# A change to a kernel

A Trainium2 kernel in raw Bass. Each change is traced through the code before it is run; then its result is given, and at the end why.

## The inputs

The reference program's inputs, by name, type and shape:

~~~text
x: float32 [16, 64, 512]
ctx_4096: float32 [16, 64, 512]
mask_BxSxS2_ff0: float32 [16, 64, 64]
g_xattn: float32 [2]
g_ffn: float32 [2]
L0_xattn_Wq: float32 [64, 64]
L0_xattn_bq: float32 [64]
L0_xattn_Wk: float32 [64, 64]
L0_xattn_bk: float32 [64]
L0_xattn_Wv: float32 [64, 64]
L0_xattn_bv: float32 [64]
L0_xattn_Wo: float32 [64, 64]
L0_xattn_bo: float32 [64]
L0_ffn_W_base: float32 [512, 512]
L0_ffn_b_base: float32 [512]
L0_ffn_W_router: float32 [8, 512]
L0_ffn_lora_A: float32 [8, 16, 512]
L0_ffn_lora_B: float32 [8, 512, 16]
L1_xattn_wq: float32 [512, 4096]
L1_xattn_wk: float32 [512, 1024]
L1_xattn_wv: float32 [512, 1024]
L1_xattn_wo: float32 [4096, 512]
L1_ffn_gate_qweight: int32 [64, 1376]
L1_ffn_gate_scales: float32 [4, 1376]
L1_ffn_gate_qzeros: int32 [4, 172]
L1_ffn_gate_g_idx: int32 [512]
L1_ffn_up_qweight: int32 [64, 1376]
L1_ffn_up_scales: float32 [4, 1376]
L1_ffn_up_qzeros: int32 [4, 172]
L1_ffn_up_g_idx: int32 [512]
L1_ffn_down_qweight: int32 [172, 512]
L1_ffn_down_scales: float32 [10, 512]
L1_ffn_down_qzeros: int32 [10, 64]
L1_ffn_down_g_idx: int32 [1376]
~~~

## The kernel

This version passes the check below. Parts that the changes do not touch are left out, as marked.

~~~python
from contextlib import ExitStack
import numpy as np
import concourse.bass as bass
from concourse import mybir
F32 = mybir.dt.float32
F32R = mybir.dt.float32r
I32 = mybir.dt.int32
U32 = mybir.dt.uint32
BF16 = mybir.dt.bfloat16
ALU = mybir.AluOpType
ACT = mybir.ActivationFunctionType
AX = mybir.AxisListType
P = 128
B, C, D = 16, 64, 512
TOK = B * C
NT = TOK // P
BT = P // C
DC = D // P
HALF = 512
NHALF = TOK // HALF
TPH = HALF // P
# ... lines 22 to 25 left out
BH = BT * LH
WG = P // BH
GW = 4
NE, RANK = 8, 16
# ... lines 30 to 35 stand in the diff
MATS = (("gate", D, INTER, GK), ("up", D, INTER, GK), ("down", INTER, D, GD))
ROW0 = (0, D, 2 * D)
COL0 = (0, INTER, 2 * INTER)
def inner(t):
    return min(P, INTER - P * t)
def carve(buf, *parts):
    views, at = {}, 0
    for name, length in parts:
        views[name] = buf[:, at:at + length]
        at += length
    assert at <= buf.shape[1]
    return views
def build_program(nc, a, out):
    with ExitStack() as top:
        def sbuf(ctx, name, shape, dt=F32):
            return ctx.enter_context(nc.sbuf_tensor(name, shape, dt))
        ps = top.enter_context(nc.psum_tensor("ps", [P, 8, 512], F32))
        x = sbuf(top, "x", [P, NT, D])
        ident = sbuf(top, "ident", [P, P])
# ... lines 55 to 61 left out
        g["piece_landed"] = [top.enter_context(nc.semaphore(f"piece_landed{i}")) for i in range(2)]
# ... lines 63 to 70 left out
        g["idx_landed"] = [top.enter_context(nc.semaphore(f"idx_landed{i}")) for i in range(2)]
        for name in ("high_ready", "low_ready", "lora_landed", "cleared", "scales_landed", "scales_step", "rest_ready", "parts_ready",
                     "rows_ready"):
            g[name] = top.enter_context(nc.semaphore(name))
        g["onehot"] = sbuf(top, "onehot", [P, 2 * D + INTER], BF16)
        g["rows"] = sbuf(top, "rows", [P, 2 * INTER + D], BF16)
# ... lines 77 to 87 stand in the diff
            g["wb_raw"] = views["wb_raw"].rearrange("p (c n) -> p c n", c=DC)
            g["la_raw"] = views["la_raw"].rearrange("p (c n) -> p c n", c=DC)
            for name in ("lb", "bb", "srow", "rest"):
                g[name] = views[name]
            g["gi"] = [views[name].bitcast(I32) for name in ("gi", "srow")]
            g["zq"] = [views[name].bitcast(I32) for name in ("zq0", "zq1")]
# ... lines 94 to 101 left out
        with ExitStack() as last:
            for name in ("xh", "xl"):
                g[name] = sbuf(last, name + "4", [P, DC, TOK], F32R)
            g["h"] = sbuf(last, "h", [P, NTI, TOK])
            g["wd"] = sbuf(last, "wd", [P, NTI, D])
            for name, cols in (("hh", TOK), ("hl", TOK), ("wdh", D), ("wdl", D)):
# ... lines 108 to 156 stand in the diff
    stats, mv, veps, rstd, mhalf = g["stats"], g["mv"], g["veps"], g["rstd"], g["mhalf"]
    with ExitStack() as ctx:
        def sb(name, shape, dt=F32):
            return ctx.enter_context(nc.sbuf_tensor(name, shape, dt))
        def sem(name):
            return ctx.enter_context(nc.semaphore(name))
        ctxt = sb("ctxt", [P, NT, D])
        w4 = sb("w4", [P, 4, P])
        bias = sb("bias", [P, 4])
# ... lines 166 to 170 left out
        xn = sb("xn", [P, 2, D])
# ... lines 172 to 176 left out
        mx = sb("mx", [P, D // P, BH])
        att = sb("att", [P, D // P, WIN, BH])
        sm = sb("sm", [P, D // P, BH])
        rs = sb("rs", [P, D // P, BH])
# ... lines 181 to 205 left out
        shifted = sem("shifted")
        exp_ready = sem("exp_ready")
# ... lines 208 to 218 left out
        S = [ps[:, 0, :], ps[:, 1, :]]
# ... lines 220 to 235 left out
        def _(sp):
# ... lines 237 to 239 left out
            sp.dma_start(w4[:, :, :], a["W4"].rearrange("p (j c) -> p j c", j=4)).then_inc(w4_landed, 16)
            sp.dma_start(ctxt[:, 0, :], cr[0:P, :]).then_inc(ctx_landed[0], 16)
# ... lines 242 to 248 stand in the diff
            for m in range(3):
                load_scales(sp, a, g, m)
            load_groups(sp, a, g, 1)
        @block.gpsimd
        def _(pool):
# ... lines 254 to 265 left out
            for s in range(NT + 1):
# ... lines 267 to 276 left out
                if s >= 1:
                    i = s - 1
                    for w in range(0, WIN // 2, 2):
# ... lines 280 to 282 left out
                        pool.tensor_tensor(r2[:, w:w + 2, :], r[:, w:w + 2, :], r[:, WIN // 2 + w:WIN // 2 + w + 2, :],
                                           ALU.add).then_inc(rsum_ready, 1)
            row_scales(pool, g, st)
        @block.scalar
        def _(act):
            act.dma_start(bias[:, :], a["bias"]).then_inc(small_landed, 16)
            act.dma_start(graw[:, :], a["gates"].partition_broadcast(P)).then_inc(small_landed, 16)
            act.dma_start(sel[:, :, :], a["sel"].rearrange("p (a b) -> p a b", a=2)).then_inc(tables_landed, 16)
            act.dma_start(ident[:, :], a["ident"]).then_inc(tables_landed, 16)
# ... lines 292 to 295 left out
            act.activation(gbo[:, :], bias[:, 3:4], ACT.Copy, scale=gate[:, 0:1]).then_inc(gate_ready, 1)
            act.wait_ge(pad_zeroed, 2)
            def project(i):
                act.wait_ge(qkv_done, 3 * i + 1)
                if i >= 2:
                    act.wait_ge(prod_ready, (PARTS - 1) * (i - 1))
                    act.wait_ge(last_prod_ready, i - 1)
                act.activation(q[:, i % 2, :], M, ACT.Identity, bias=bias[:, 0:1]).then_inc(qkv_ready, 1)
                act.wait_ge(qkv_done, 3 * i + 2)
                act.activation(kpad[:, i % 2, PAD_L:PAD_L + D], RING[0], ACT.Identity, bias=bias[:, 1:2])\
                   .then_inc(qkv_ready, 1)
                act.wait_ge(qkv_done, 3 * i + 3)
                if i >= 3:
                    act.wait_ge(r_ready, WIN * (i - 2))
                act.activation(vpad[:, i % 3, PAD_L:PAD_L + D], RING[1], ACT.Identity, bias=bias[:, 2:3])\
                   .then_inc(qkv_ready, 1)
            def output(i):
# ... lines 313 to 315 left out
                act.activation(o[:, :], M, ACT.Identity, bias=gbo[:, 0:1], scale=gate[:, 0:1]).then_inc(o_ready, 1)
# ... lines 317 to 413 left out
        def _(pe):
            pe.wait_ge(w4_landed, 16)
            def project(i):
                pe.wait_ge(xn_ready, i + 1)
                if i >= 3:
                    pe.wait_ge(o_ready, i - 2)
                pe.matmul(M, w4[:, 0, :], xn[:, i % 2, :], start=True, stop=True).then_inc(qkv_done, 1)
                pe.wait_ge(ctx_landed[i], 16)
                if i >= 3:
                    pe.wait_ge(r_ready, WIN * (i - 2))
                for j in (1, 2):
                    pe.matmul(RING[j - 1], w4[:, j, :], ctxt[:, i, :], start=True, stop=True).then_inc(qkv_done, 1)
            def reduce_heads(i, part):
# ... lines 427 to 432 left out
                for u in (2 * part, 2 * part + 1):
                    dst = S[u // 4][32 * (u % 4):32 * (u % 4) + 32, :]
# ... lines 435 to 506 left out
        last = dve.bn_aggr(g["mv"][:, i, :], g["stats"][:, i, :])
# ... lines 508 to 523 left out
        last = pe.transpose(g["ps"][:, banks[i % len(banks)], c * P:(c + 1) * P], xn[:, i % 2, c * P:(c + 1) * P], g["ident"][:, :])
# ... lines 525 to 548 left out
def three_passes(pe, dst, lhs, rhs, chunks, first=True, final=True):
    for c in range(chunks):
        (lh, ll), (rh, rl) = lhs(c), rhs(c)
        pe.matmul(dst, lh, rh, start=(first and c == 0), stop=False)
        pe.matmul(dst, lh, rl, start=False, stop=False)
        last = pe.matmul(dst, ll, rh, start=False, stop=(final and c == chunks - 1))
    return last
def lora_loads(sp, a, g):
    er = NE * RANK
    landed = g["lora_landed"]
# ... lines 559 to 575 left out
def scales_scalar(act, g, m, k):
    ncols = MATS[m][2]
    rows, rest, cols = g["rows"], g["rest"], slice(COL0[m], COL0[m] + ncols)
# ... lines 579 to 588 left out
def scales_pool(pool, g, m, k):
    ncols = MATS[m][2]
    cols = slice(COL0[m], COL0[m] + ncols)
    before = (g["srow"] if k == 0 else g["rest"])[0:96, 0:ncols]
    pool.wait_ge(g["scales_step"], 3 * m + (1 if k == 0 else 3))
    pool.tensor_tensor(g["rest"][0:96, 0:ncols], before, g["rows"][0:96, cols], ALU.subtract).then_inc(g["rest_ready"], 1)
def load_groups(sp, a, g, m):
    name, k, ncols, groups = MATS[m]
    landed = g["idx_landed"][m % 2]
# ... lines 598 to 605 left out
def routed_lora(nc, a, g):
    ps, x, ident, gate = g["ps"], g["x"], g["ident"], g["gate"]
    ER = NE * RANK
    with ExitStack() as ctx:
        def sb(name, shape, dt=F32):
            return ctx.enter_context(nc.sbuf_tensor(name, shape, dt))
        def sem(name):
            return ctx.enter_context(nc.semaphore("b_" + name))
        xn = sb("b_xn", [P, 2, D])
# ... lines 615 to 665 left out
        def _(sp):
            cT = a["ctxT"].rearrange("(c p) t -> p c t", p=P)
            for u in range(DC * NHALF):
                c, h = u % DC, u // DC
                if u >= 2:
                    sp.wait_ge(cl_ready, u - 1)
                if u == 2:
# ... lines 673 to 678 stand in the diff
            pool.wait_ge(g["lora_landed"], 16 * LORA_LOADS)
            pool.wait_ge(wh_ready, 1)
            pool.tensor_tensor(lal[:, :, :], la_raw[:, :, :], lah[:, :, :].bitcast(F32), ALU.subtract).then_inc(wl_ready, 1)
            pool.wait_ge(wh_ready, 2)
            pool.tensor_tensor(wbl[:, :, :], wb_raw[:, :, :], wbh[:, :, :].bitcast(F32), ALU.subtract).then_inc(wl_ready, 1)
            pool.wait_ge(gb_ready, 1)
            for i in range(NT):
                pool.wait_ge(n["xn_ready"], i + 1)
                pool.tensor_tensor(x[:, i, :], x[:, i, :], gb[:, :], ALU.add).then_inc(xb_ready, 1)
            for u in range(DC * NHALF):
                c, h = u % DC, u // DC
# ... lines 690 to 696 stand in the diff
        def _(act):
            act.wait_ge(g["lora_landed"], 16 * LORA_LOADS)
            act.activation(lah[:, :, :], la_raw[:, :, :], ACT.Copy).then_inc(wh_ready, 1)
            norm_scalar(act, g, n, XT)
            act.activation(wbh[:, :, :], wb_raw[:, :, :], ACT.Copy).then_inc(wh_ready, 1)
            act.activation(gb[:, :], bb[:, :], ACT.Copy, scale=gate[:, 2:3]).then_inc(gb_ready, 1)
            for h in range(NHALF):
                act.wait_ge(small_done, h + 1)
                act.activation(lgT[:, h * HALF:(h + 1) * HALF], ps[0:NE, SMALL[h], :], ACT.Copy).then_inc(small_ready, 1)
            for h in range(NHALF):
                act.wait_ge(small_done, NHALF + h + 1)
                act.activation(hT[:, h * HALF:(h + 1) * HALF], ps[:, SMALL[h], :], ACT.Copy).then_inc(small_ready, 1)
            act.wait_ge(diff_ready, 1)
            act.activation(e2[:, :], dl[:, :], ACT.Exp).then_inc(e2_ready, 1)
            for u in range(DC * NHALF):
# ... lines 712 to 718 stand in the diff
            norm_vector(dve, g, n, xn, XT)
            chain = [0]
# ... lines 721 to 747 left out
                    dve.tensor_scalar(g["rows"][z, COL0[m]:COL0[m] + ncols], gi[z, 0:ncols], 1.0, None, ALU.add)\
# ... lines 749 to 760 left out
            dve.tensor_tensor(dl[:, :], top8[:, :, 1], top8[:, :, 0], ALU.subtract).then_inc(diff_ready, 1)
# ... lines 762 to 780 left out
            dve.wait_ge(small_ready, 2 * NHALF)
# ... lines 782 to 802 left out
        def _(pe):
            norm_tensor(pe, g, n, xn, XT)
            pe.wait_ge(wl_ready, 1)
            def small(part, h):
                cols = slice(ER, ER + NE) if part == 0 else slice(0, ER)
                t = slice(h * HALF, (h + 1) * HALF)
                if part == 0:
                    pe.wait_ge(n["xl_ready"], TPH * (h + 1))
                else:
                    pe.wait_ge(small_ready, h + 1)
                three_passes(pe, ps[0:cols.stop - cols.start, SMALL[h], :], lambda c: (lah[:, c, cols], lal[:, c, cols]),
                             lambda c: (g["xh"][:, c, t], g["xl"][:, c, t]), DC).then_inc(small_done, 1)
# ... lines 815 to 817 left out
            pe.wait_ge(small_ready, NHALF)
# ... lines 819 to 828 left out
            def experts(i):
# ... lines 830 to 832 left out
                pe.transpose(ps[:, WX, 0:P], wx[:, i % 2, :], ident[:, :]).then_inc(wxT_done, 1)
# ... lines 834 to 841 left out
                experts(i)
def rotary_attention(nc, a, g):
# ... lines 844 to 866 stand in the diff
        def sb(name, shape, dt=F32):
            return ctx.enter_context(nc.sbuf_tensor(name, shape, dt))
        def sem(name):
            return ctx.enter_context(nc.semaphore("c_" + name))
        ch, cl = g["ch"], g["cl"]
        cs = sb("cs", [P, 2, C])
        woh = g["woh"] = sb("woh", [P, 2, GRP, D], F32R)
# ... lines 874 to 895 stand in the diff
        vproj_done = sem("vproj_done")
        vT_ready = sem("vT_ready")
        vtr_done = sem("vtr_done")
# ... lines 899 to 910 stand in the diff
        oh_ready, ol_ready = sem("oh_ready"), sem("ol_ready")
# ... lines 912 to 937 stand in the diff
                r = NROT * sl + p
                h = sl % NHALF
# ... lines 940 to 955 stand in the diff
                    due = piece_due(c, last)
# ... lines 957 to 966 stand in the diff
            with pool.Fori(0, PAIRS - 1) as b:
                steps(b, False)
            steps(PAIRS - 1, True)
            row_scales(pool, g, st)
# ... lines 971 to 980 stand in the diff
            def values_out(b, sl):
# ... lines 982 to 1014 stand in the diff
                if due:
                    piece, db, odd = due
# ... lines 1017 to 1024 stand in the diff
            for i in range(TPH, NT):
                norm_high(act, g, n, XT, i)
            values(0, 0)
            high_piece(act, g, 0, 0, O01)
            high_piece(act, g, 0, 0, O23)
# ... lines 1030 to 1037 left out
        def _(dve):
            def rotary(b, sl, p):
                r = NROT * sl + p
                count = NROT * SLOTS2 * b + r
                bank = ps[:, PROJ[BANK_OF[p]], :].rearrange("p (b t) -> p b t", t=C)
                dve.wait_ge(proj_done, count + 1)
                if r >= 2:
                    dve.wait_ge(rope_ready, count - 1)
                A = ra[:, r % 2, :].rearrange("p (b t) -> p b t", t=C)
                R_ = rb[:, r % 2, :].rearrange("p (b t) -> p b t", t=C)
                nb = HALF // C
                hd = DK // 2
                dve.tensor_tensor(A, bank, cs[:, 0, :].unsqueeze(1).broadcast_to([P, nb, C]), ALU.mult)
# ... lines 1051 to 1096 stand in the diff
                dve.scalar_tensor_tensor(x[:, i, :], ps[:, WO[c % 2], :], gate[:, 1:2], x[:, i, :], ALU.mult, ALU.add)\
                   .then_inc(x_ready, 1)
# ... lines 1099 to 1101 left out
            def step(b, c, last=False):
                sl, j = c // TPH, c % TPH
                early = last and c >= STEPS2 - TPH
                if tile_exists(c - 3, last) and not (last and c > STEPS2 - TPH):
                    low_out(b, c - 3)
# ... lines 1107 to 1132 stand in the diff
            for p in range(1, NROT):
# ... lines 1134 to 1140 stand in the diff
                for c in BODY:
                    step(b, c)
            for c in BODY:
                step(PAIRS - 1, c, last=True)
            row_variances(dve, g, st)
        @block.tensor
# ... lines 1147 to 1170 stand in the diff
                last.then_inc(proj_done, 1)
            def project_v(b, sl):
# ... lines 1173 to 1221 stand in the diff
                three_passes(pe, ps[:, WO[c % 2], :],
                             lambda h: (oh[:, c % 2, h * P:(h + 1) * P], ol[:, c % 2, h * P:(h + 1) * P]),
                             lambda h: (woh[:, head % 2, h, :], wol[:, head % 2, h, :]), GRP).then_inc(wo_done, 1)
# ... lines 1225 to 1244 stand in the diff
            norm_turn(pe, g, n, xn, XT, 0)
            norm_turn(pe, g, n, xn, XT, 1)
            norm_turn(pe, g, n, xn, XT, 2)
            norm_turn(pe, g, n, xn, XT, 3)
            project_v(0, 0)
            norm_turn(pe, g, n, xn, XT, 4)
            norm_turn(pe, g, n, xn, XT, 5)
            pe.wait_ge(n["xl_ready"], TPH)
# ... lines 1253 to 1268 left out
def load_unit(sp, a, g, u):
# ... lines 1270 to 1276 left out
    if m < 2:
        for c in range(DC):
            src = bass.AP(q.tensor, q.offset + rows_packed * c * ncols + P * t, [[ncols, rows_packed], [0, PACK], [1, w]])
            sp.dma_start(g["qraw"][:, u % 2, c * P:c * P + w], src).then_inc(g["q_landed"][u % 2], 16)
    else:
        src = bass.AP(q.tensor, q.offset + rows_packed * t * ncols, [[ncols, w // PACK], [0, PACK], [1, ncols]])
        sp.dma_start(g["qraw"][0:w, u % 2, :], src).then_inc(g["q_landed"][u % 2], 16)
def gate_up(nc, a, g):
    ps, x, ident, gate, h, wd = g["ps"], g["x"], g["ident"], g["gate"], g["h"], g["wd"]
    onehot, rows = g["onehot"], g["rows"]
    with ExitStack() as ctx:
        def sb(name, shape, dt=F32):
            return ctx.enter_context(nc.sbuf_tensor(name, shape, dt))
        def sem(name):
            return ctx.enter_context(nc.semaphore("d_" + name))
        xn = sb("d_xn", [P, 2, D])
# ... lines 1293 to 1308 left out
        Z, SC = (0, 1), (2, 3)
# ... lines 1310 to 1318 left out
        def landed(u):
# ... lines 1320 to 1361 left out
        def _(dve):
# ... lines 1363 to 1367 left out
            def unpack(u):
# ... lines 1369 to 1375 left out
                if m == 2:
                    dst = wd[0:inner(t), t, :]
                else:
                    if t >= 1:
                        dve.wait_ge(wl_ready, 2 * (t - 1) + m + 1)
                    dst = unit_view(wf[:, m, :], t, m)
# ... lines 1382 to 1407 left out
        def _(pe):
            def zeros_and_scales(u):
# ... lines 1410 to 1412 left out
                pieces = [(ROW0[m] + c * P, P, COL0[m] + t * P, c * P, inner(t)) for c in range(DC)]
                if m == 2:
                    pieces = [(ROW0[m] + t * P, inner(t), COL0[m], 0, D)]
# ... lines 1416 to 1466 left out
def down(nc, a, g, out):
    ps, x, gate, h, wd = g["ps"], g["x"], g["gate"], g["h"], g["wd"]
    with ExitStack() as ctx:
        def sb(name, shape, dt=F32):
            return ctx.enter_context(nc.sbuf_tensor(name, shape, dt))
        def sem(name):
            return ctx.enter_context(nc.semaphore("e_" + name))
# ... lines 1474 to 1482 left out
        def _(sp):
            rows = out.rearrange("b s d -> (b s) d")
# ... lines 1485 to 1507 left out
        def _(pe):
            for t in range(NTI):
# ... lines 1510 to 1512 left out
                for i in range(NT):
                    tok = slice(i * P, (i + 1) * P)
                    last = three_passes(pe, ps[:, i, :], lambda c: (hh[0:w, t % 2, tok], hl[0:w, t % 2, tok]),
                                        lambda c: (wdh[0:w, t % 2, :], wdl[0:w, t % 2, :]), 1,
                                        first=(t == 0), final=(t == NTI - 1))
# ... lines 1518 to 1568 left out
        for part in ("qweight", "scales", "qzeros", "g_idx"):
# ... lines 1570 to 1580 left out
~~~

## The check

Each version is built for the chip and then run in the instruction-level simulator with its race detector on. The run must end, and the outputs must be finite and agree with the reference within bounds. A version can fail by a data race, a semaphore race, a deadlock, NaN or inf, wrong values, a read of memory that it has not written, or a refusal by the build. The simulator fills memory that was never written with NaN and refuses most reads of bytes that still belong to an earlier tile. The race detector takes semaphore waits and drains, with what follows from them, as order. Queue order serves between TensorE's matmuls and transposes, except in the row-tile case below; on another engine it does not order a compute instruction's write after an earlier compute instruction's read, whatever the distance. It also counts as data races, when nothing orders them, two engines on one PSUM bank and 32-partition quadrant, reads included; two matmuls from different row tiles of one tiling mode into one bank and quadrant; and two Pool instructions in which different Q7 cores both read or both write the same 16 partitions, the cores being counted from each operand's start partition. A wait on an engine's compute instruction covers its earlier compute instructions. Most reads of SBUF or PSUM bytes last written under another tensor's name are refused, padding included.

## Change 1, to the kernel above

~~~diff
--- before.py
+++ after.py
@@ -30,6 +30,7 @@
 LORA_SCALE = 32.0 / 16.0
 NQ, NKV, DK = 32, 8, 128
 GRP = NQ // NKV
+PIECES = 6
 INTER, PACK, BITS = 1376, 8, 4
 NTI = -(-INTER // P)
 GK, GD = D // 128, INTER // 128
@@ -77,11 +78,10 @@
         with ExitStack() as first:
             g["stage"] = sbuf(first, "stage", [P, 2, 2 * D])
             shared = sbuf(first, "shared", [P, 8 * TOK])
-            views = carve(shared, ("qT", GRP * TOK), ("kT", TOK), ("vT", HALF), ("mask", NT * C), ("ra", 2 * HALF), ("rb", 2 * HALF))
-            g["qT"] = views["qT"].rearrange("p (h t) -> p h t", h=GRP)
+            views = carve(shared, ("qT", GRP * TOK), ("kT", TOK), ("vT", HALF), ("ra", 2 * HALF), ("rb", 2 * HALF))
+            g["qT"] = views["qT"].rearrange("p (i b h t) -> p i b h t", i=NT, b=BT, h=GRP)
             g["kT"] = views["kT"]
             g["vT"] = views["vT"]
-            g["mask"] = views["mask"].rearrange("p (i k) -> p i k", i=NT)
             g["ra"], g["rb"] = (views[name].rearrange("p (b t) -> p b t", b=2) for name in ("ra", "rb"))
             views = carve(shared, ("wb_raw", DC * D), ("la_raw", DC * (NE * RANK + NE)), ("lb", D), ("bb", D), ("gi", INTER),
                           ("srow", INTER), ("rest", INTER), ("zq0", INTER // PACK), ("zq1", INTER // PACK))
@@ -108,49 +108,45 @@
                 g[name] = sbuf(last, name, [P, 2, cols], F32R)
             gate_up(nc, a, g)
             down(nc, a, g, out)
-KV, Q01, Q23, O01, O23 = range(5)
+WK, Q01, Q23, WV, O01, O23 = range(PIECES)
 def piece_number(pair, odd, piece):
-    return 10 * pair + 5 * odd + piece
-def stage_view(g, odd, piece):
-    buf = g["stage"][:, (5 * odd + piece) % 2, :]
-    if piece == KV:
-        return buf.rearrange("p (j c n) -> p j c n", j=2, c=DC)
+    return PIECES * (2 * pair + odd) + piece
+def stage_view(g, piece):
+    buf = g["stage"][:, piece % 2, :]
+    if piece in (WK, WV):
+        return buf[:, 0:DC * DK].rearrange("p (c n) -> p c n", c=DC)
     if piece in (Q01, Q23):
         return buf.rearrange("p (c n) -> p c n", c=DC)
     return buf.rearrange("p (h n) -> p h n", h=2)
 def piece_view(g, odd, piece, part):
-    if piece == KV:
-        return g["wkv" + part][:, :, :, :]
+    if piece in (WK, WV):
+        return g["wkv" + part][:, 0 if piece == WK else 1, :, :]
     if piece in (Q01, Q23):
-        half = piece - Q01
+        half = 0 if piece == Q01 else 1
         return g["wq" + part][:, :, half * 2 * DK:(half + 1) * 2 * DK]
     half = piece - O01
     return g["wo" + part][:, odd, 2 * half:2 * half + 2, :]
 def load_piece(sp, a, g, pair, odd, piece, first=False):
     if not first:
         sp.wait_ge(g["low_ready"], piece_number(pair, odd, piece) - 1)
-    dst = stage_view(g, odd, piece)
-    landed = g["piece_landed"][(5 * odd + piece) % 2]
+    dst = stage_view(g, piece)
+    landed = g["piece_landed"][piece % 2]
     kv, w = 2 * pair + odd, 2 * DK
-    if piece == KV:
-        for j, name in enumerate(("wk", "wv")):
-            src = a[name].rearrange("(c p) n -> p c n", p=P)[:, :, bass.ds(kv * DK, DK)]
-            sp.dma_start(dst[:, j, :, :], src).then_inc(landed, 16)
+    if piece in (WK, WV):
+        src = a["wk" if piece == WK else "wv"].rearrange("(c p) n -> p c n", p=P)[:, :, bass.ds(kv * DK, DK)]
     elif piece in (Q01, Q23):
-        src = a["wq"].rearrange("(c p) n -> p c n", p=P)[:, :, bass.ds((2 * kv + piece - Q01) * w, w)]
-        sp.dma_start(dst, src).then_inc(landed, 16)
+        src = a["wq"].rearrange("(c p) n -> p c n", p=P)[:, :, bass.ds((2 * kv + (0 if piece == Q01 else 1)) * w, w)]
     else:
         src = a["wo"][bass.ds((2 * kv + piece - O01) * w, w), :].rearrange("(h p) n -> p h n", p=P)
-        sp.dma_start(dst, src).then_inc(landed, 16)
+    sp.dma_start(dst, src).then_inc(landed, 16)
 def landed_count(pair, odd, piece):
-    n = 5 * odd + piece
-    return 96 * pair + 16 * sum(2 if k % 5 == KV else 1 for k in range(n % 2, n + 1, 2))
+    return 16 * (PIECES // 2 * (2 * pair + odd) + piece // 2 + 1)
 def high_piece(act, g, pair, odd, piece):
-    act.wait_ge(g["piece_landed"][(5 * odd + piece) % 2], landed_count(pair, odd, piece))
-    act.activation(piece_view(g, odd, piece, "h"), stage_view(g, odd, piece), ACT.Copy).then_inc(g["high_ready"], 1)
+    act.wait_ge(g["piece_landed"][piece % 2], landed_count(pair, odd, piece))
+    act.activation(piece_view(g, odd, piece, "h"), stage_view(g, piece), ACT.Copy).then_inc(g["high_ready"], 1)
 def low_piece(pool, g, pair, odd, piece):
     pool.wait_ge(g["high_ready"], piece_number(pair, odd, piece) + 1)
-    pool.tensor_tensor(piece_view(g, odd, piece, "l"), stage_view(g, odd, piece),
+    pool.tensor_tensor(piece_view(g, odd, piece, "l"), stage_view(g, piece),
                        piece_view(g, odd, piece, "h").bitcast(F32), ALU.subtract).then_inc(g["low_ready"], 1)
 def windowed_attention(nc, a, g):
     ps, x, ident, gate = g["ps"], g["x"], g["ident"], g["gate"]
@@ -242,7 +238,7 @@
             for i in range(1, NT):
                 sp.dma_start(x[:, i, :], xr[i * P:(i + 1) * P, :]).then_inc(x_landed[i], 16)
                 sp.dma_start(ctxt[:, i, :], cr[i * P:(i + 1) * P, :]).then_inc(ctx_landed[i], 16)
-            load_piece(sp, a, g, 0, 0, KV, first=True)
+            load_piece(sp, a, g, 0, 0, WK, first=True)
             load_piece(sp, a, g, 0, 0, Q01, first=True)
             lora_loads(sp, a, g)
             load_groups(sp, a, g, 0)
@@ -673,6 +669,7 @@
                     load_groups(sp, a, g, 2)
                 sp.dma_start(c_raw[:, u % 2, :], cT[:, c, h * HALF:(h + 1) * HALF]).then_inc(c_landed[u % 2], 16)
             load_piece(sp, a, g, 0, 0, Q23)
+            load_piece(sp, a, g, 0, 0, WV)
             load_piece(sp, a, g, 0, 0, O01)
         @block.gpsimd
         def _(pool):
@@ -690,7 +687,7 @@
                 t = slice(h * HALF, (h + 1) * HALF)
                 pool.wait_ge(ch_ready, u + 1)
                 pool.tensor_tensor(cl[:, c, t], c_raw[:, u % 2, :], ch[:, c, t].bitcast(F32), ALU.subtract).then_inc(cl_ready, 1)
-            for piece in (KV, Q01, Q23):
+            for piece in (WK, Q01, Q23, WV):
                 low_piece(pool, g, 0, 0, piece)
             row_scales(pool, g, st)
         @block.scalar
@@ -712,7 +709,7 @@
                 c, h = u % DC, u // DC
                 act.wait_ge(c_landed[u % 2], 16 * (u // 2 + 1))
                 act.activation(ch[:, c, h * HALF:(h + 1) * HALF], c_raw[:, u % 2, :], ACT.Copy).then_inc(ch_ready, 1)
-            for piece in (KV, Q01, Q23):
+            for piece in (WK, Q01, Q23, WV):
                 high_piece(act, g, 0, 0, piece)
         @block.vector
         def _(dve):
@@ -844,23 +841,27 @@
     ps, x, ident, gate = g["ps"], g["x"], g["ident"], g["gate"]
     wqh, wql, wkvh, wkvl = g["wqh"], g["wql"], g["wkvh"], g["wkvl"]
     SCALE = float(np.float32(1.0) / np.sqrt(np.float32(DK)))
-    SLOTS = NKV * NHALF
-    STEPS = SLOTS * TPH
     NROT = 1 + GRP
-    PIECE_OF = {(0, 1): KV, (0, 2): Q01, (1, 0): Q23, (1, 1): O01, (1, 2): O23}
+    HP = GRP // 2
+    GROUPS = HP * BT
+    PACK2 = 2 * C
+    KEYS = GROUPS * C
     PAIRS, SLOTS2, STEPS2 = NKV // 2, 2 * NHALF, 2 * NHALF * TPH
     HEAD = 5
     BODY = range(HEAD, HEAD + STEPS2)
+    PIECE_AT = {1: WK, 2: Q01, 3: Q23, 4: WV, 5: O01, 6: O23}
+    ROTARY_OF = {0: (0, 1), 1: (2, 3), 2: (4,), 3: ()}
+    BANK_OF = (0, 1, 0, 1, 0)
     def projecting(c, last):
         return not (last and c // TPH + 1 >= SLOTS2)
     def tile_exists(c, last):
         return c >= 0 and not (last and c >= STEPS2)
     def piece_due(c, last):
-        sl = c // TPH
-        if last and sl // NHALF + 1 >= 2:
+        nxt = c // NT + 1
+        piece = PIECE_AT.get(c % NT)
+        if piece is None or (last and nxt >= 2):
             return None
-        piece = PIECE_OF.get((sl % NHALF, c % TPH))
-        return None if piece is None else (piece, (sl // NHALF + 1) // 2, (sl // NHALF + 1) % 2)
+        return piece, nxt // 2, nxt % 2
     def step_number(b, c):
         return STEPS2 * b + c
     with ExitStack() as ctx:
@@ -874,22 +875,21 @@
         wol = g["wol"] = sb("wol", [P, 2, GRP, D], F32R)
         vh = sb("vh", [P, NT, DK], F32R)
         vl = sb("vl", [P, NT, DK], F32R)
-        s = sb("s", [P, 2, GRP, C])
-        mx = sb("c_mx", [P, GRP])
-        sm = sb("c_sm", [P, GRP])
-        rs = sb("c_rs", [P, 2, GRP])
-        bd = sb("bd", [P, 2, GRP, P])
-        ah = sb("ah", [P, GRP * P], F32R)
-        al = sb("al", [P, GRP * P], F32R)
+        mask = sb("mask", [P, NT, BT * C])
+        xn = sb("c_xn", [P, 2, D])
+        s, pr = (xn[:, j, :].rearrange("p (b k) -> p b k", b=2) for j in range(2))
+        mn = sb("c_mn", [P, 2, GROUPS])
+        sm = sb("c_sm", [P, 2, GROUPS])
+        rs = sb("c_rs", [P, 2, GROUPS])
+        ah = sb("ah", [P, KEYS], F32R)
+        al = sb("al", [P, KEYS], F32R)
         oh = sb("oh", [P, 2, GRP * P], F32R)
         ol = sb("ol", [P, 2, GRP * P], F32R)
-        xn = bd[:, :, :, :].rearrange("p b h k -> p b (h k)")
         n = norm_sems(sem, "n")
         st = stat_sems(sem)
         low_ready = g["low_ready"]
-        qT, kT, vT, mask, ra, rb = (g[name] for name in ("qT", "kT", "vT", "mask", "ra", "rb"))
+        qT, kT, vT, ra, rb = (g[name] for name in ("qT", "kT", "vT", "ra", "rb"))
         loaded = sem("loaded")
-        bd_zeroed = sem("bd_zeroed")
         proj_done = sem("proj_done")
         rope_a = sem("rope_a")
         rope_ready = sem("rope_ready")
@@ -899,12 +899,10 @@
         vh_ready, vl_ready = sem("vh_ready"), sem("vl_ready")
         sc_done = sem("sc_done")
         masked = sem("masked")
-        max_ready = sem("max_ready")
-        shifted = sem("shifted")
+        min_ready = sem("min_ready")
         exp_ready = sem("exp_ready")
-        sum_ready = sem("sum_ready")
         rs_ready = sem("rs_ready")
-        bd_ready = sem("bd_ready")
+        pr_ready = sem("pr_ready")
         aT_done = sem("aT_done")
         ah_ready, al_ready = sem("ah_ready"), sem("al_ready")
         pv_done = sem("pv_done")
@@ -912,26 +910,31 @@
         wo_done = sem("wo_done")
         x_ready = sem("x_ready")
         PROJ = (0, 1)
-        SCB = (2, 3)
-        TR, PV, WO = 4, 5, (6, 7)
+        SC, TR, PV, WO = 2, 3, (4, 5), (6, 7)
         XT = (2, 3, 6, 7)
+        weighted_sum = ps[:, PV[0]:PV[1] + 1, 0:KEYS].rearrange("p k (h q) -> p k h q", h=GRP)
+        def by_batch(buf, c):
+            return buf[:, c % 2, :].rearrange("p (h k q) -> p k h q", h=GRP, k=BT)
+        def value_banks(b, sl):
+            return (PV[0], PV[1]) if sl == 0 and isinstance(b, int) and b == 0 else (PROJ[1], PROJ[1])
         block = ctx.enter_context(nc.Block())
         @block.sync
         def _(sp):
             sp.dma_start(cs[:, :, :], a["rope"].rearrange("p (a t) -> p a t", a=2)).then_inc(loaded, 16)
-            sp.dma_start(mask[:, :, :], a["mask"].rearrange("(i b) q k -> (b q) i k", b=BT)).then_inc(loaded, 16)
+            for r in range(2):
+                for k in range(BT):
+                    sp.dma_start(mask[r * C:(r + 1) * C, :, k * C:(k + 1) * C],
+                                 a["mask"].rearrange("(i b) q k -> b q i k", b=BT)[k]).then_inc(loaded, 16)
             load_piece(sp, a, g, 0, 0, O23)
             with sp.Fori(0, PAIRS - 1) as b:
-                for piece in range(5):
+                for piece in range(PIECES):
                     load_piece(sp, a, g, b, 1, piece)
-                for piece in range(5):
+                for piece in range(PIECES):
                     load_piece(sp, a, g, b + 1, 0, piece)
-            for piece in range(5):
+            for piece in range(PIECES):
                 load_piece(sp, a, g, PAIRS - 1, 1, piece)
             load_unit(sp, a, g, 0)
             load_unit(sp, a, g, 1)
-        BANK_OF = (0, 0, 1, 0, 1)
-        ROTARY_OF = {0: (0,), 1: (1, 2), 2: (3,), 3: (4,)}
         @block.gpsimd
         def _(pool):
             def rotary_sum(b, sl, p):
@@ -940,16 +943,16 @@
                 pool.wait_ge(rope_a, SLOTS2 * NROT * b + r + 1)
                 if sl >= 1:
                     pool.wait_ge(sc_done, STEPS2 * b + max(TPH * (sl - 1), 1))
-                dst = (kT[:, :] if p == 0 else qT[:, p - 1, :])[:, h * HALF:(h + 1) * HALF]
-                pool.tensor_tensor(dst, ra[:, r % 2, :], rb[:, r % 2, :], ALU.add).then_inc(rope_ready, 1)
-            def shift(b, c):
-                pool.wait_ge(max_ready, STEPS2 * b + c + 1)
-                pool.tensor_tensor(s[:, c % 2, :, :], s[:, c % 2, :, :],
-                                   mx[:, :].unsqueeze(2).broadcast_to([P, GRP, C]), ALU.subtract).then_inc(shifted, 1)
+                if p == 0:
+                    pool.tensor_tensor(kT[:, h * HALF:(h + 1) * HALF], ra[:, r % 2, :], rb[:, r % 2, :], ALU.add)\
+                        .then_inc(rope_ready, 1)
+                else:
+                    turn = lambda buf: buf[:, r % 2, :].rearrange("p (i b t) -> p i b t", i=TPH, b=BT)
+                    pool.tensor_tensor(qT[:, h * TPH:(h + 1) * TPH, :, p - 1, :], turn(ra), turn(rb), ALU.add)\
+                        .then_inc(rope_ready, 1)
             def steps(b, last):
                 for c in range(STEPS2):
                     sl, j = c // TPH, c % TPH
-                    shift(b, c)
                     if projecting(c, last):
                         for p in ROTARY_OF[j]:
                             rotary_sum(b, sl + 1, p)
@@ -957,10 +960,7 @@
                     if due:
                         piece, db, odd = due
                         low_piece(pool, g, b + db, odd, piece)
-            rotary_sum(0, 0, 0)
-            pool.wait_ge(n["xt_done"], NT)
-            pool.memset(bd[:, :, :, :], 0.0).then_inc(bd_zeroed, 1)
-            for p in range(1, NROT):
+            for p in range(NROT):
                 rotary_sum(0, 0, p)
             low_piece(pool, g, 0, 0, O01)
             low_piece(pool, g, 0, 0, O23)
@@ -971,10 +971,15 @@
         @block.scalar
         def _(act):
             def high_part(b, piece, odd):
-                if piece == KV:
-                    act.wait_ge(vproj_done, SLOTS2 * b + NHALF * odd)
-                elif piece in (Q01, Q23):
-                    act.wait_ge(proj_done, NROT * (SLOTS2 * b + NHALF * odd - 1) + 2 * (piece - Q01) + 3)
+                before = SLOTS2 * b + NHALF * odd
+                if piece == WK:
+                    act.wait_ge(proj_done, NROT * (before - 1) + 1)
+                elif piece == Q01:
+                    act.wait_ge(proj_done, NROT * (before - 1) + 3)
+                elif piece == Q23:
+                    act.wait_ge(proj_done, NROT * before)
+                elif piece == WV:
+                    act.wait_ge(vproj_done, before)
                 else:
                     act.wait_ge(wo_done, step_number(b, NT * (odd - 1)) + 1)
                 high_piece(act, g, b, odd, piece)
@@ -982,33 +987,35 @@
                 act.wait_ge(vproj_done, SLOTS2 * b + sl + 1)
                 if sl >= 1:
                     act.wait_ge(vtr_done, SLOTS2 * b + sl)
-                act.activation(vT, ps[:, PROJ[1], :], ACT.Copy).then_inc(vT_ready, 1)
+                act.activation(vT, ps[:, value_banks(b, sl)[0], :], ACT.Copy).then_inc(vT_ready, 1)
             def values(b, sl):
                 h = sl % NHALF
                 act.wait_ge(vtr_done, SLOTS2 * b + sl + 1)
                 if sl >= NHALF:
                     act.wait_ge(pv_done, step_number(b, TPH * (sl - 1)))
-                act.activation(vh[:, h * TPH:(h + 1) * TPH, :], ps[:, TR, :].rearrange("p (i d) -> p i d", i=TPH),
+                act.activation(vh[:, h * TPH:(h + 1) * TPH, :],
+                               ps[:, value_banks(b, sl)[1], :].rearrange("p (i d) -> p i d", i=TPH),
                                ACT.Copy).then_inc(vh_ready, 1)
             def exps(b, c):
-                act.wait_ge(shifted, step_number(b, c) + 1)
-                act.activation(s[:, c % 2, :, :], s[:, c % 2, :, :], ACT.Exp).then_inc(exp_ready, 1)
+                act.wait_ge(min_ready, step_number(b, c) + 1)
+                for u in range(GROUPS):
+                    part = s[:, c % 2, u * C:(u + 1) * C]
+                    act.activation(part, part, ACT.Exp, scale=-1.0, bias=mn[:, c % 2, u:u + 1],
+                                   accum_out=sm[:, c % 2, u:u + 1]).then_inc(exp_ready, 1)
             def turned(b, c):
                 act.wait_ge(aT_done, step_number(b, c) + 1)
                 if c >= 1:
                     act.wait_ge(pv_done, step_number(b, c))
-                act.activation(ah[:, :], ps[:, TR, :], ACT.Copy).then_inc(ah_ready, 1)
+                act.activation(ah[:, :], ps[:, TR, 0:KEYS], ACT.Copy).then_inc(ah_ready, 1)
             def high_out(b, c):
                 act.wait_ge(pv_done, step_number(b, c) + 1)
                 if c >= 2:
                     act.wait_ge(wo_done, step_number(b, c) - 1)
-                act.activation(oh[:, c % 2, :], ps[:, PV, :], ACT.Copy).then_inc(oh_ready, 1)
+                act.activation(by_batch(oh, c), weighted_sum, ACT.Copy).then_inc(oh_ready, 1)
             def step(b, c, last=False):
                 sl, j = c // TPH, c % TPH
                 if tile_exists(c - 2, last):
                     turned(b, c - 2)
-                if projecting(c, last) and j == 2:
-                    values(b, sl + 1)
                 if tile_exists(c, last):
                     exps(b, c)
                 due = piece_due(c, last)
@@ -1017,8 +1024,10 @@
                     high_part(b + db, piece, odd)
                 if tile_exists(c - 2, last):
                     high_out(b, c - 2)
-                if projecting(c, last) and j == 0:
+                if projecting(c, last) and j == 2:
                     values_out(b, sl + 1)
+                if projecting(c, last) and j == 3:
+                    values(b, sl + 1)
             for i in range(TPH):
                 norm_high(act, g, n, XT, i)
             values_out(0, 0)
@@ -1051,46 +1060,39 @@
                 dve.tensor_tensor(R_[0:hd], bank[hd:DK], cs[0:hd, 1, :].unsqueeze(1).broadcast_to([hd, nb, C]), ALU.mult)
                 dve.tensor_tensor(R_[hd:DK], bank[0:hd], cs[hd:DK, 1, :].unsqueeze(1).broadcast_to([hd, nb, C]), ALU.mult)\
                    .then_inc(rope_a, 1)
-            def maximum(b, c):
+            def minimum(b, c):
                 i, m = c % NT, step_number(b, c)
                 dve.wait_ge(sc_done, m + 1)
                 if c >= 2:
-                    dve.wait_ge(bd_ready, 2 * (m - 1))
-                bank = ps[:, SCB[c % 2], :].rearrange("p (h k) -> p h k", h=GRP)
-                for k in range(BT):
-                    rows = slice(k * C, (k + 1) * C)
-                    dve.scalar_tensor_tensor(s[rows, c % 2, :, :], bank[rows, :, k * C:(k + 1) * C], SCALE,
-                                             mask[rows, i, :].unsqueeze(1).broadcast_to([C, GRP, C]), ALU.mult, ALU.add)\
-                       .then_inc(masked, 1)
-                dve.wait_ge(masked, 2 * (m + 1))
-                if c >= 1:
-                    dve.wait_ge(shifted, m)
-                dve.tensor_reduce(mx[:, :], s[:, c % 2, :, :], AX.X, ALU.max).then_inc(max_ready, 1)
-            def sums(b, c):
+                    dve.wait_ge(pr_ready, m - 1)
+                dve.scalar_tensor_tensor(s[:, c % 2, :].rearrange("p (h k) -> p h k", h=HP),
+                                         ps[:, SC, 0:KEYS].rearrange("p (h k) -> p h k", h=HP), -SCALE,
+                                         mask[:, i, :].unsqueeze(1).broadcast_to([P, HP, BT * C]), ALU.mult, ALU.subtract)\
+                   .then_inc(masked, 1)
+                dve.wait_ge(masked, m + 1)
+                dve.tensor_reduce(mn[:, c % 2, :], s[:, c % 2, :].rearrange("p (u k) -> p u k", u=GROUPS), AX.X, ALU.min)\
+                   .then_inc(min_ready, 1)
+            def probabilities(b, c):
                 m = step_number(b, c)
-                dve.wait_ge(exp_ready, m + 1)
-                dve.tensor_reduce(sm[:, :], s[:, c % 2, :, :], AX.X, ALU.add).then_inc(sum_ready, 1)
-                dve.wait_ge(sum_ready, m + 1)
-                dve.reciprocal(rs[:, c % 2, :], sm[:, :]).then_inc(rs_ready, 1)
+                dve.wait_ge(exp_ready, GROUPS * (m + 1))
+                dve.reciprocal(rs[:, c % 2, :], sm[:, c % 2, :]).then_inc(rs_ready, 1)
                 dve.wait_ge(rs_ready, m + 1)
                 if c >= 2:
                     dve.wait_ge(aT_done, m - 1)
-                for k in range(BT):
-                    rows = slice(k * C, (k + 1) * C)
-                    dve.tensor_tensor(bd[rows, c % 2, :, k * C:(k + 1) * C], s[rows, c % 2, :, :],
-                                      rs[rows, c % 2, :].unsqueeze(2).broadcast_to([C, GRP, C]), ALU.mult)\
-                       .then_inc(bd_ready, 1)
+                dve.tensor_tensor(pr[:, c % 2, :].rearrange("p (u k) -> p u k", u=GROUPS),
+                                  s[:, c % 2, :].rearrange("p (u k) -> p u k", u=GROUPS),
+                                  rs[:, c % 2, :].unsqueeze(2).broadcast_to([P, GROUPS, C]), ALU.mult).then_inc(pr_ready, 1)
             def low_values(b, sl):
                 i0 = sl % NHALF * TPH
                 dve.wait_ge(vh_ready, SLOTS2 * b + sl + 1)
-                dve.tensor_tensor(vl[:, i0:i0 + TPH, :], ps[:, TR, :].rearrange("p (i d) -> p i d", i=TPH),
+                dve.tensor_tensor(vl[:, i0:i0 + TPH, :], ps[:, value_banks(b, sl)[1], :].rearrange("p (i d) -> p i d", i=TPH),
                                   vh[:, i0:i0 + TPH, :].bitcast(F32), ALU.subtract).then_inc(vl_ready, 1)
             def low_turned(b, c):
                 dve.wait_ge(ah_ready, step_number(b, c) + 1)
-                dve.tensor_tensor(al[:, :], ps[:, TR, :], ah[:, :].bitcast(F32), ALU.subtract).then_inc(al_ready, 1)
+                dve.tensor_tensor(al[:, :], ps[:, TR, 0:KEYS], ah[:, :].bitcast(F32), ALU.subtract).then_inc(al_ready, 1)
             def low_out(b, c):
                 dve.wait_ge(oh_ready, step_number(b, c) + 1)
-                dve.tensor_tensor(ol[:, c % 2, :], ps[:, PV, :], oh[:, c % 2, :].bitcast(F32), ALU.subtract).then_inc(ol_ready, 1)
+                dve.tensor_tensor(by_batch(ol, c), weighted_sum, by_batch(oh, c).bitcast(F32), ALU.subtract).then_inc(ol_ready, 1)
             def add(b, c, last):
                 i, m = c % NT, step_number(b, c)
                 dve.wait_ge(wo_done, m + 1)
@@ -1107,26 +1109,27 @@
                 if tile_exists(c - 2, last):
                     low_turned(b, c - 2)
                 if tile_exists(c, last):
-                    maximum(b, c)
-                if projecting(c, last):
-                    rotary(b, sl + 1, ROTARY_OF[j][0])
-                    if j == 2:
-                        low_values(b, sl + 1)
+                    minimum(b, c)
+                units = ROTARY_OF[j] if projecting(c, last) else ()
+                for p in units[:1]:
+                    rotary(b, sl + 1, p)
                 if tile_exists(c - 3, last):
                     add(b, c - 3, last)
                 if early and tile_exists(c - 2, last):
                     low_out(b, c - 2)
                 if tile_exists(c, last):
-                    sums(b, c)
-                if projecting(c, last) and j == 1:
-                    rotary(b, sl + 1, ROTARY_OF[j][1])
+                    probabilities(b, c)
+                for p in units[1:]:
+                    rotary(b, sl + 1, p)
+                if projecting(c, last) and j == 3:
+                    low_values(b, sl + 1)
             norm_rows(dve, g, n, xn, 0)
             norm_rows(dve, g, n, xn, 1)
             for i in range(2, NT):
                 norm_rows(dve, g, n, xn, i)
                 norm_low(dve, g, n, XT, i - 2)
                 if i == 3:
-                    dve.wait_ge(loaded, 32)
+                    dve.wait_ge(loaded, 16 * (1 + 2 * BT))
                     rotary(0, 0, 0)
             norm_low(dve, g, n, XT, NT - 2)
             norm_low(dve, g, n, XT, NT - 1)
@@ -1134,7 +1137,6 @@
                 rotary(0, 0, p)
                 if p == 2:
                     low_values(0, 0)
-            dve.wait_ge(bd_zeroed, 1)
             for c in range(HEAD):
                 step(0, c)
             with dve.Fori(0, PAIRS - 1) as b:
@@ -1147,24 +1149,22 @@
         def _(pe):
             def project(b, sl, p):
                 h = sl % NHALF
-                count = NROT * (SLOTS2 * b + sl) + p
+                count = NROT * (SLOTS2 * b + sl)
                 t = slice(h * HALF, (h + 1) * HALF)
                 dst = ps[:, PROJ[BANK_OF[p]], :]
                 if p == 0 and sl >= 1:
-                    pe.wait_ge(rope_a, count - 1)
-                elif p == 1:
                     pe.wait_ge(rope_a, count)
-                elif p == 2:
-                    pe.wait_ge(vT_ready, SLOTS2 * b + sl + 1)
-                elif p >= 3:
-                    pe.wait_ge(rope_a, count - 1)
-                pieces = 10 * b + 5 * (sl // NHALF)
+                elif p == 1 and sl >= 1:
+                    pe.wait_ge(vl_ready, SLOTS2 * b + sl)
+                elif p >= 2:
+                    pe.wait_ge(rope_a, count + p - 1)
+                pieces = PIECES * (2 * b + sl // NHALF)
                 if p == 0:
-                    pe.wait_ge(low_ready, pieces + KV + 1)
+                    pe.wait_ge(low_ready, pieces + WK + 1)
                     last = three_passes(pe, dst, lambda k: (wkvh[:, 0, k, :], wkvl[:, 0, k, :]),
                                         lambda k: (ch[:, k, t], cl[:, k, t]), DC)
                 else:
-                    pe.wait_ge(low_ready, pieces + Q01 + (p - 1) // 2 + 1)
+                    pe.wait_ge(low_ready, pieces + (Q01 if p <= 2 else Q23) + 1)
                     cols = slice((p - 1) * DK, p * DK)
                     last = three_passes(pe, dst, lambda k: (wqh[:, k, cols], wql[:, k, cols]),
                                         lambda k: (g["xh"][:, k, t], g["xl"][:, k, t]), DC)
@@ -1173,49 +1173,56 @@
                 h = sl % NHALF
                 t = slice(h * HALF, (h + 1) * HALF)
                 if sl >= 1:
-                    pe.wait_ge(rope_a, NROT * (SLOTS2 * b + sl))
-                three_passes(pe, ps[:, PROJ[1], :], lambda k: (wkvh[:, 1, k, :], wkvl[:, 1, k, :]),
+                    pe.wait_ge(rope_a, NROT * (SLOTS2 * b + sl) + 4)
+                pe.wait_ge(low_ready, PIECES * (2 * b + sl // NHALF) + WV + 1)
+                three_passes(pe, ps[:, value_banks(b, sl)[0], :], lambda k: (wkvh[:, 1, k, :], wkvl[:, 1, k, :]),
                              lambda k: (ch[:, k, t], cl[:, k, t]), DC).then_inc(vproj_done, 1)
             def turn_v(b, sl):
                 pe.wait_ge(vT_ready, SLOTS2 * b + sl + 1)
-                if sl >= 1:
-                    pe.wait_ge(al_ready, step_number(b, TPH * (sl - 1)) + 1)
                 for i in range(TPH):
-                    last = pe.transpose(ps[:, TR, i * P:(i + 1) * P], vT[:, i * P:(i + 1) * P], ident[:, :])
+                    last = pe.transpose(ps[:, value_banks(b, sl)[1], i * P:(i + 1) * P], vT[:, i * P:(i + 1) * P], ident[:, :])
                 last.then_inc(vtr_done, 1)
             def scores(b, c):
-                m = step_number(b, c)
+                m, i = step_number(b, c), c % NT
                 if c % TPH == 0:
                     pe.wait_ge(rope_ready, NROT * (SLOTS2 * b + c // TPH + 1))
-                if c >= 2:
-                    pe.wait_ge(masked, 2 * (m - 1))
-                t = slice(c % NT * P, (c % NT + 1) * P)
-                for h in range(GRP):
-                    last = pe.matmul(ps[:, SCB[c % 2], h * P:(h + 1) * P], qT[:, h, t], kT[:, t], start=True, stop=True)
+                if c >= 1:
+                    pe.wait_ge(masked, m)
+                dst = ps[:, SC, 0:KEYS]
+                for hp in range(HP):
+                    for k in range(BT):
+                        u = hp * BT + k
+                        last = pe.matmul(dst[:, u * C:(u + 1) * C],
+                                         qT[:, i, k, 2 * hp:2 * hp + 2, :].rearrange("p h t -> p (h t)"),
+                                         kT[:, i * P + k * C:i * P + (k + 1) * C], start=True, stop=True)
                 last.then_inc(sc_done, 1)
-            def turn(b, c, end):
+            def turn(b, c):
                 m = step_number(b, c)
-                pe.wait_ge(bd_ready, 2 * (m + 1))
+                pe.wait_ge(pr_ready, m + 1)
                 if c >= 1:
                     pe.wait_ge(al_ready, m)
-                if c == 0:
-                    pe.wait_ge(vl_ready, 1)
-                elif c % TPH == 1 and projecting(c, end):
-                    pe.wait_ge(vl_ready, SLOTS2 * b + c // TPH + 2)
-                for h in range(GRP):
-                    last = pe.transpose(ps[:, TR, h * P:(h + 1) * P], bd[:, c % 2, h, :], ident[:, :])
+                dst = ps[:, TR, 0:KEYS]
+                for hp in range(HP):
+                    last = pe.transpose(dst[:, hp * P:(hp + 1) * P], pr[:, c % 2, hp * P:(hp + 1) * P], ident[:, :])
                 last.then_inc(aT_done, 1)
             def weighted(b, c):
                 m, i = step_number(b, c), c % NT
                 pe.wait_ge(al_ready, m + 1)
                 if c >= 1:
                     pe.wait_ge(ol_ready, m)
-                three_passes(pe, ps[:, PV, :], lambda k: (vh[:, i, :], vl[:, i, :]),
-                             lambda k: (ah[:, :], al[:, :]), 1).then_inc(pv_done, 1)
+                if c % TPH == 0:
+                    pe.wait_ge(vl_ready, SLOTS2 * b + c // TPH + 1)
+                passes = ((vh, ah), (vh, al), (vl, ah))
+                for u, (v, w) in enumerate(passes):
+                    for k in range(BT):
+                        rows = slice(k * C, (k + 1) * C)
+                        last = pe.matmul(ps[:, PV[k], 0:KEYS], v[rows, i, :], w[rows, :],
+                                         start=(u == 0), stop=(u == len(passes) - 1))
+                last.then_inc(pv_done, 1)
             def project_out(b, c):
                 m, head = step_number(b, c), c // NT
                 if c % NT == 0:
-                    pe.wait_ge(low_ready, 10 * b + 5 * head + O23 + 1)
+                    pe.wait_ge(low_ready, PIECES * (2 * b + head) + O23 + 1)
                 pe.wait_ge(ol_ready, m + 1)
                 if c >= 2:
                     pe.wait_ge(x_ready, m - 1)
@@ -1225,20 +1232,21 @@
             def step(b, c, last=False):
                 sl, j = c // TPH, c % TPH
                 more = projecting(c, last)
+                units = ROTARY_OF[j] if more else ()
                 if tile_exists(c - 2, last):
-                    turn(b, c - 2, last)
-                if more:
-                    project(b, sl + 1, ROTARY_OF[j][0])
-                    if j == 2:
-                        turn_v(b, sl + 1)
+                    turn(b, c - 2)
+                for p in units[:1]:
+                    project(b, sl + 1, p)
                 if tile_exists(c - 3, last):
                     project_out(b, c - 3)
                 if tile_exists(c - 2, last):
                     weighted(b, c - 2)
-                if more and j == 0:
+                for p in units[1:]:
+                    project(b, sl + 1, p)
+                if more and j == 2:
                     project_v(b, sl + 1)
-                if more and j == 1:
-                    project(b, sl + 1, ROTARY_OF[j][1])
+                if more and j == 3:
+                    turn_v(b, sl + 1)
                 if tile_exists(c + 1, last):
                     scores(b, c + 1)
             project(0, 0, 0)
~~~

### Trace

1. The hunks in order.
- `PIECES = 6` is added.
- `mask` leaves `shared`; `qT` becomes `p i b h t`.
- `KV` splits into `WK` and `WV`; the stage slot is `piece % 2`, one DMA a piece, with a new `landed_count`.
- The early phases load, round and subtract `WV` too.
- New constants: `GROUPS = 4`, `KEYS = 256`, `PIECE_AT`, `ROTARY_OF`, `BANK_OF`.
- `mask` gets its own tensor; `s` and `pr` alias `xn`; `mn`, `sm`, `rs` have two slots; `bd`, `bd_zeroed`, `shifted`, `sum_ready` go.
- Banks: `SC` 2, `TR` 3, `PV` (4, 5), `WO` (6, 7); `value_banks`; four mask DMAs.
- Pool: `shift` and the memset go.
- ScalarE: new `high_part` waits, four `Exp` with `accum_out`, `values` moved.
- VectorE: `minimum`, `probabilities`.
- TensorE: new `project` waits, `scores`, `turn`, `weighted` on two row tiles.

2. Pieces. `landed_count` for kv 0 gives 16, 16, 32, 32, 48, 48, for kv 1 `WK` 64, for kv 7 `O23` 384. That is three DMAs per semaphore per head. `load_piece` n waits `low_ready >= n - 1`, so piece n-2 has left the slot and one DMA is in flight per semaphore. In `routed_lora`, `WV` (3) waits for 2 and `O01` for 3; Pool supplies 4 there. The counts agree.

3. `high_part` waits, for b=0, odd=1, `before = 2`. `WK` at c=1 waits `proj_done >= 6`: slot 1, p=0, issued in step 0. `Q01` at c=2 waits for 8: p=2, step 1. `Q23` at c=3 waits for 10: p=4, step 2. `WV` at c=4 waits `vproj_done >= 2`: `project_v(0, 1)`, step 2. Each is the last reader of the old weights. `project(0, 2, 0)` in step 4 wants `low_ready >= 7`, made in Pool's step 1; `project_v(0, 2)` in step 6 wants 10, made in step 4. No cycle forms.

4. Projection banks, slot 1. p=0 (bank 0) waits `rope_a >= 5`, slot 0's p=4. p=1 (bank 1) waits `vl_ready >= 1`; slot 0's values lay in banks 4 and 5, and the last bank-1 reader, rotary p=3, is covered by `rope_a >= 5`. p=2, 3, 4 wait 6, 7, 8, the rotary two units back in the same bank. `project_v` waits `rope_a >= 9` (p=3); `turn_v` waits `vT_ready`; `low_values` waits `vh_ready`; slot 2's p=1 waits `vl_ready >= 2`. Bank 1 passes from engine to engine by a wait each time.

5. Banks 4 and 5 at the start. `weighted(0, 0)` has `pe.wait_ge(vl_ready, ... + 1)`, which follows `values(0, 0)` and through `vtr_done` the copy of bank 4. `project_v(0, 0)` waits `low_ready >= 4`, met in the earlier phase. The placement of `turn_v(0, 0)` is left out. In the `Fori` body c runs 5 to 20, so sl >= 1 and `value_banks` returns `PROJ[1]`.

6. `SC` and `TR` are also `XT` banks. `scores(0, 0)` waits `rope_ready >= 5`, which follows rotary p=4; VectorE issues that after `norm_low(NT - 1)`, so the wait covers the norm's reads. `scores(c)` waits `masked >= m` before reusing bank 2. Its four matmuls have `start=True, stop=True` on disjoint columns; the Trainium skill, "PSUM — Partial Sum Buffer", says a first matmul clears bits and leaves data. In `weighted` the two row tiles write banks 4 and 5, one group each, so no bank is shared across them.

7. Does dropping `pool.wait_ge(n["xt_done"], NT)` let `masked` overwrite `xn` under the norm's transposes? `minimum(0, 0)` waits `sc_done >= 1`, and that matmul follows all `norm_turn` transposes on TensorE. The wait covers them.

8. `mn`, `sm`, `rs`, slot c % 2. Does the `tensor_reduce` into `mn` at step 2 overtake the exps of step 0? `probabilities(0)` waited `exp_ready >= 4` earlier on VectorE. Does `accum_out` into `sm` at step 2 overtake the reciprocal of step 0? It waits `min_ready >= 3`, a later VectorE instruction. The reciprocal at step 2 follows `pr_ready >= 1` in `minimum(2)`, which also frees `s`. `pr` is reused after `aT_done >= m - 1`. All close.

9. Values. The score rows are (r, t) for head 2hp + r, the columns (hp, k, key). The mask DMA puts batch k's mask in columns k*64 for both r; `16 * (1 + 2 * BT) = 80` counts five DMAs. `-SCALE*x - mask`, its minimum, and `Exp(-s + mn)` form the softmax, each row sum at least 1. The transpose yields rows (k, key) and columns (hp, r, t), which is (h, q). `by_batch` restores (h, k, q) for `project_out`. The layout is right.

10. Does Pool's wait on `sc_done` still protect `qT` and `kT`? For sl=2 it is `max(4, 1) = 4`: tiles 0 to 3, the readers of half 0. For sl=1, half 1 was last read by tiles 12 to 15 of the previous pair; `16b + 1` covers them.

11. Does anything order a rotary's write of `ra`, `rb` after Pool's read? The printed code has `r % 2` as slot and `if r >= 2: dve.wait_ge(rope_ready, count - 1)`. For slot 1, p=0: r=5, count=5, it waits for 4, Pool's sum r=3, same slot. Across pairs, r=20 of b and r=0 of b+1 share parity. Pool runs `rotary_sum(b, 4, p)` for c=12 to 14 with the same r, consistent.

12. Pool's order against VectorE's prologue. Pool's p=1 waits `rope_a >= 2`, nothing else. In steps, Pool's `rotary_sum(0, 1, 0)` waits `sc_done >= 1` and `rope_a >= 6`; `low_piece(O01)`, `low_piece(O23)` before it wait on ScalarE's prologue, after `values(0, 0)`. VectorE step 0 ends with rotary(1, 1), needing `proj_done >= 7` from TensorE step 0. Step 1's rotary(1, 2) needs `rope_ready >= 6`. TensorE step 2 runs `turn(0)`, p=4, `weighted(0)`, `project_v`, `scores(3)`; ScalarE runs `turned(0)`, exps 2, `high_part(Q01)`, `high_out(0)`, `values_out`. At step 3 `project_out(0)` waits for `low_out(0)`, VectorE's first act there; `turn_v` precedes `scores(4)`, which needs `rope_ready >= 10` from step 2. No wait looks forward.

13. Neighbours on Pool. With `shift` gone, `rotary_sum` calls and `low_piece` are adjacent; all start at partition 0 over 128 partitions, so each core keeps its own 16. The four exps touch disjoint columns of `s`, `mn`, `sm`.

14. Legality and space. The `scalar_tensor_tensor` has one PSUM input, a 3-D pattern. The `qT` slice `h t` merges, 128 contiguous elements. The operands of `weighted` both start at partition k*64; whether a 64-row float32r row tile builds, the Trainium skill does not say. `mask` adds 4 KiB per partition, while `s` frees 2 KiB and `ah`, `al` 2 KiB; the small tiles add 32 bytes or so, and the total cannot be formed.

15. Tail, last pair. c=12 to 15 are `early`: `low_out(c - 2)` runs in the same step; tile 9 goes at c=12 by the first branch, tiles 10 to 15 by the second through c=17. `projecting` ends at c=12, `piece_due` at c=8; `weighted(12)` wants `vl_ready >= 16`, given at c=11.

16. Weighing. No printed line leaves a race, a cycle or a wrong index. The riskiest new access is TensorE's rewrite of bank 1 after the values passed through it, closed by `pe.wait_ge(vl_ready, SLOTS2 * b + sl)`. What remains open is the build's view of the row-tiled float32r matmuls and of space. The forecast is a pass.

Verdict before the run: it passes the check (chance of passing: 66 in 100).

### Result

The version passed the check. It also gave the right result on a Trainium2 chip.

## Why change 1 passed

A near version failed with a data race:

~~~text
PsumBankConflict: PSUM bank conflict (core 0): PE WRITE(ps) and the earlier DVE READ(ps) both use PSUM bank 2, partitions 0-31, and nothing orders them: the earlier instruction is DVE instruction #428 and engine PE is only synchronized with DVE instructions through #427.
[cut]
~~~

From that version to this one (the hunks that bear on the fault; 5 others are left out):

~~~diff
--- before.py
+++ after.py
@@ -913,10 +913,5 @@
         SC, TR, PV, WO = 2, 3, (4, 5), (6, 7)
         XT = (2, 3, 6, 7)
-        def half_of(bank, c):
-            at = (c % 2) * KEYS
-            return ps[:, bank, at:at + KEYS]
-        def weighted_sum(c):
-            at = (c % 2) * KEYS
-            return ps[:, PV[0]:PV[1] + 1, at:at + KEYS].rearrange("p k (h q) -> p k h q", h=GRP)
+        weighted_sum = ps[:, PV[0]:PV[1] + 1, 0:KEYS].rearrange("p k (h q) -> p k h q", h=GRP)
         def by_batch(buf, c):
             return buf[:, c % 2, :].rearrange("p (h k q) -> p k h q", h=GRP, k=BT)
@@ -1072,5 +1067,5 @@
                     dve.wait_ge(pr_ready, m - 1)
                 dve.scalar_tensor_tensor(s[:, c % 2, :].rearrange("p (h k) -> p h k", h=HP),
-                                         half_of(SC, c).rearrange("p (h k) -> p h k", h=HP), -SCALE,
+                                         ps[:, SC, 0:KEYS].rearrange("p (h k) -> p h k", h=HP), -SCALE,
                                          mask[:, i, :].unsqueeze(1).broadcast_to([P, HP, BT * C]), ALU.mult, ALU.subtract)\
                    .then_inc(masked, 1)
@@ -1192,7 +1187,7 @@
                 if c % TPH == 0:
                     pe.wait_ge(rope_ready, NROT * (SLOTS2 * b + c // TPH + 1))
-                if c >= 2:
-                    pe.wait_ge(masked, m - 1)
-                dst = half_of(SC, c)
+                if c >= 1:
+                    pe.wait_ge(masked, m)
+                dst = ps[:, SC, 0:KEYS]
                 for hp in range(HP):
                     for k in range(BT):
~~~

The tightest place is PSUM bank 2. The old code alternated scores over two banks, `SCB = (2, 3)`, so waiting for the read two steps back was enough. The change puts every step's scores in `SC`, bank 2. `scores` therefore waits for the step just before: `if c >= 1: pe.wait_ge(masked, m)`. `minimum` increments `masked` once a step, on the instruction that reads the bank, so `m` increments cover step m-1.

The near version alternated halves of the bank through `half_of(SC, c)`, columns 0 to 255 and 256 to 511, and kept the two-step wait, `if c >= 2: pe.wait_ge(masked, m - 1)`. `scores(0, 1)` then had no wait on `masked`, and could write the upper half while `minimum(0, 0)` read the lower half. The message shows PE synchronized through DVE #427, one short of the read at #428. It does not name the pair; #428 is likely that `scalar_tensor_tensor`.

The deciding rule is in the Trainium skill, "PSUM — Partial Sum Buffer": two engines on one bank and quadrant collide even at different addresses, with an error and wrong data. The message agrees with it. The near version on a chip: not run. This version gave the right result on a chip.

The trace in hindsight. Step 6 decided it: `scores(c)` waits `masked >= m` before it reuses bank 2. Step 16 ranked bank 1 as the riskiest access; the near version failed in bank 2.

Step 15 is incomplete in "c=12 to 15 are `early`": `early` holds for c >= 12, through c=20 in the last pair. Its tile counts are right.

Step 7, "follows all `norm_turn` transposes", rested on left-out lines for tiles 6 and 7, and step 6's cover of the norm's reads on the left-out `norm_low`.

The result settles step 14's doubts: the 64-row float32r matmuls build and the space suffices.

To carry over. When a change shrinks a PSUM result and moves it from two alternating banks into one, check that the TensorE write waits for the other engine's read of the step just before. Disjoint columns of one bank and quadrant do not make two buffers.
